# A change to a kernel

A Trainium2 kernel in raw Bass. Each change is traced through the code before it is run; then its result is given, and at the end why.

## The inputs

The reference program's inputs, by name, type and shape:

~~~text
x: float32 [12500, 96]
src: int32 [200000]
dst: int32 [200000]
edge_attr_96: float32 [200000, 96]
L0_gnn_Wq: float32 [96, 96]
L0_gnn_bq: float32 [96]
L0_gnn_Wk: float32 [96, 96]
L0_gnn_bk: float32 [96]
L0_gnn_We: float32 [96, 96]
L0_gnn_be: float32 [96]
L0_gnn_Wv: float32 [96, 96]
L0_gnn_bv: float32 [96]
L1_gnn_Wl: float32 [96, 96]
L1_gnn_bl: float32 [96]
L1_gnn_Wr: float32 [96, 96]
L1_gnn_gamma: float32 [96]
L1_gnn_beta: float32 [96]
~~~

## The kernel

This version passes the check below. Parts that the changes do not touch are left out, as marked.

~~~python
from contextlib import ExitStack
import concourse.bass as bass
from concourse import mybir
F32 = mybir.dt.float32
BF16 = mybir.dt.bfloat16
I32 = mybir.dt.int32
I16 = mybir.dt.int16
ALU = mybir.AluOpType
ACT = mybir.ActivationFunctionType
AX_X = mybir.AxisListType.X
P = 128
HEADS = 8
PARTS = 3
WIN = P // PARTS
ROWS_W = WIN * PARTS
TILES = 4
ROWS = P * TILES
RING = 4
EPS = 1e-5
Z_EPS = 1e-6
CLIP = 5.0
ROUND = 1.5 * 2.0 ** 23
def graph_attention_then_sage_kernel(nc, x, src, dst, edge_attr_t, Wq, bq, Wk, bk, We, be, Wv, bv,
                                     Wl, bl, Wr, gamma, beta, out):
    N, D = x.shape
    E = src.shape[0]
    DH = D // HEADS
    KV = 2 * D
    KVQ = 3 * D
    MSG = D + HEADS
    NB = -(-(-(-E // ROWS)) // RING) * RING
    RINGS = NB // RING
    G = -(-N // ROWS)
    NT = G * TILES
    NPAD = G * ROWS
    FULL = N // P
    REST = N - FULL * P
    USED = -(-N // P)
    LASTB = NB - RING
    STRIDE = (RINGS - 2) // (G - 1)
    BPG = STRIDE * RING
    LATE = RING - 1
    QCH = NB // 4
    WHOLE = E // ROWS
    assert G % 2 == 1 and NB % 4 == 0 and QCH <= P and WHOLE > 3 * QCH and N + WIN <= NPAD and N < 2 ** 15
    assert RINGS - 2 == STRIDE * (G - 1)
    def start_of(b):
        return min(b * ROWS, E - ROWS) if isinstance(b, int) else b * ROWS
    def only_repeats(b):
        return isinstance(b, int) and repeated_partitions(b) == P
    def gathers(k, w, j):
        return w * sum(not only_repeats(b) for b in range(k, NB, RING)) + (j + 1)
    def repeated_partitions(b):
        return min(max(b * ROWS - (E - ROWS), 0), ROWS) // TILES
    kv_tab = nc.dram_tensor("kv_tab", [NPAD, KV], F32, kind="Internal").ap()
    q_tab = nc.dram_tensor("q_tab", [NPAD * PARTS, D], BF16, kind="Internal").ap()
    rel_tab = nc.dram_tensor("rel_tab", [NB, ROWS], I16, kind="Internal").ap()
    h1_tab = nc.dram_tensor("h1_tab", [NPAD, D], F32, kind="Internal").ap()
    def node_rows(table, g):
        return table[bass.ds(g * ROWS, ROWS), :].rearrange("(t p) f -> p t f", p=P)
    def edges(vec, b):
        return vec[bass.ds(start_of(b), ROWS)]
    with ExitStack() as ctx:
        def sb(name, shape, dt=F32):
            return ctx.enter_context(nc.sbuf_tensor(name, shape, dt))
        def sem(name):
            return ctx.enter_context(nc.semaphore(name))
        x_sb = sb("x_sb", [P, NT, D])
# ... lines 69 to 91 left out
        def setup_only(columns):
            taken[0] += columns
            return h_flat[:, taken[0] - columns:taken[0]]
# ... lines 95 to 136 left out
        psum = ctx.enter_context(nc.psum_tensor("psum", [P, 8, 512], F32))
# ... lines 138 to 143 left out
        s_x = sem("s_x")
# ... lines 145 to 166 left out
        s_sum_step = sem("s_sum_step")
# ... lines 168 to 237 left out
        CONSTS = 13
        PADDED, IOTAS, IDENTITY, ONE, ONE_ROWS, CLEARED = 1, 4, 6, 9, 13, 14
        X_FIRST, X_LOADS = 3, 4
        def passes(eng):
            eng.wait_ge(s_base, 1)
            return eng.value_load(passes_i[0:1, 0:1], min_val=1, max_val=N // WIN + 1)
        def base_of(eng, b, w):
            first = eng.value_load(base_i[0:1, bass.ds(b, 1)], min_val=0, max_val=N - 1)
            node = first + w * WIN
            return (node + (node > N) * (N - node)).with_bounds(min_val=0, max_val=N)
        def orderly(eng):
            eng.wait_ge(s_base, 1)
            return eng.value_load(orderly_i[0:1, 0:1], min_val=0, max_val=1)
        def edge_steps(eng, w, step, in_order=None, midway=(), behind=()):
            def one(b, k, j):
                step(b, k, w * NB + b, w * RINGS + j,
                     isinstance(b, int) and b == 0, isinstance(b, int) and b == NB - 1, j)
            def rings(g, i0, i1):
                with eng.Fori(i0, i1) as i:
                    j = i + (g * STRIDE + 1)
                    for k in range(RING):
                        one(j * RING + k, k, j)
            def between(stages, g):
                due = [(late, fn) for late, fn in stages if not (isinstance(g, int) and g < late)]
                if due:
                    with eng.If(in_order == 1):
                        for late, fn in due:
                            fn(g - late)
            def group_rings(g):
                if any(not (isinstance(g, int) and g < late) for late, fn in midway):
                    rings(g, 0, STRIDE // 2)
                    between(midway, g)
                    rings(g, STRIDE // 2, STRIDE)
                else:
                    rings(g, 0, STRIDE)
                between(behind, g)
# ... lines 274 to 304 left out
        def added(g, turns):
            return turns * NB + 2 if turns is not None else g * BPG + (BPG + LATE + 2)
        def node_stages(eng, *stages):
            depth = max(behind for behind, fn in stages)
            start = max(2, depth + depth % 2)
            rounds = (G - start) // 2
            def apart(s):
                for behind, fn in stages:
                    if 0 <= s - behind < G:
                        fn(s - behind, (s - behind) % 2, (s - behind) // 2)
            for s in range(start):
                apart(s)
            with eng.Fori(0, rounds) as r:
                for s in (start, start + 1):
                    for behind, fn in stages:
                        fn(r * 2 + (s - behind), (s - behind) % 2, r + (s - behind) // 2)
            for s in range(start + 2 * rounds, G + depth):
                apart(s)
        def stores(k):
            return 16 * ((G + 1 - k) // 2 + 1)
        def used_rows(g, t):
            return min(max(N - g * ROWS - t * P, 0), P)
        def is_last(g):
            return isinstance(g, int) and g == G - 1
        def group(g):
            return bass.ds(g * TILES, TILES)
        block = ctx.enter_context(nc.Block())
        @block.sync
        def _(sp):
# ... lines 334 to 365 left out
            def store_tables(g, k, j):
                sp.wait_ge(s_kvq_out, g + 3)
                sp.dma_start(node_rows(kv_tab, g), kvq_out[:, k, :, 0:KV]).then_inc(s_kvst[k], 16)
                sp.wait_ge(s_qlow, g + 3)
                sp.dma_start(q_tab[bass.ds(g * ROWS * PARTS, ROWS * PARTS), :]
                             .rearrange("(t p s) f -> p t (s f)", p=P, s=PARTS),
                             q_out[:, k, :, :, :].rearrange("p t s f -> p t (s f)")).then_inc(s_qst[k], 16)
            node_stages(sp, (0, store_tables))
            with sp.Fori(0, passes(sp)) as w:
                def load(b, k, n, turn, first, last, j):
# ... lines 376 to 393 left out
                def load1(b, k, n, turn, first, last, j):
                    if only_repeats(b):
                        return
                    sp.wait_ge(s_agg1, n + 1)
                    sp.dma_start(idx[:, k, :], edges(src, b).rearrange("(p t) -> p t", t=TILES)).then_inc(s_idx1[k], 16)
                def load_own(g):
                    sp.wait_ge(s_h1st, 16 * (G + 1))
                    sp.wait_ge(s_own_ps, g + 1)
                    sp.sem_inc(s_gate, 1)
                    sp.dma_start(normed[:, 0, :, :], node_rows(h1_tab, g)).then_inc(s_own_ld, 16)
                edge_steps(sp, w, load1, in_order, midway=[(0, load_own)])
            other_groups(sp, in_order, [(-1, load_own)])
            def store_out(g, k, j):
                sp.wait_ge(s_o, g + 1)
                if is_last(g):
                    for t in range(TILES):
                        rows = used_rows(g, t)
                        if rows:
                            at = g * ROWS + t * P
                            sp.dma_start(out[at:at + rows, :], h_sb[0:rows, g * TILES + t, :]).then_inc(s_out, 16)
                else:
                    sp.dma_start(node_rows(out, g), h_sb[:, group(g), :]).then_inc(s_out, 16)
            node_stages(sp, (0, store_out))
            sp.wait_ge(s_out, 16 * (G - 1 + USED - (G - 1) * TILES))
        @block.gpsimd
        def _(pool):
            def made(ins, count=[0]):
                ins.then_inc(s_pool, 1)
                count[0] += 1
                pool.wait_ge(s_pool, count[0])
# ... lines 424 to 438 left out
            def third_part(g, k, j):
                pool.wait_ge(s_qmid, g + 1)
                pool.sem_inc(s_gate, 1)
                pool.tensor_tensor(q_out[:, k, :, 2, :], q_rest[:, k, :, :], q_out[:, k, :, 1, :],
                                   ALU.subtract).then_inc(s_qlow, 1)
            node_stages(pool, (0, third_part))
            for k in range(2):
                pool.wait_ge(s_kvst[k], stores(k))
            with pool.Fori(0, passes(pool)) as w:
                def gather(b, k, n, turn, first, last, j):
                    if only_repeats(b):
                        return
                    pool.wait_ge(s_idx[k], gathers(k, w, j) * 16)
                    pool.sem_inc(s_gate, 1)
                    pool.wait_ge(s_msg, n + 1)
                    pool.sem_inc(s_gate, 1)
                    for t in range(TILES):
                        pool.indirect_dma_start(
                            out=kv_slot[k][:, t, :], out_offset=None, in_=kv_tab[:, :],
                            in_offset=bass.IndirectOffsetOnAxis(ap=idx[:, k, t:t + 1], axis=0)).then_inc(s_kv[k], 16)
                edge_steps(pool, w, gather)
            pool.wait_ge(s_acc0, 1)
            for k in range(RING):
                pool.memset(h1_slot[k][:, :, D:D + 1], 1.0).then_inc(s_ones_col, 1)
                pool.wait_ge(s_ones_col, k + 1)
            pool.wait_ge(s_h1st, 16 * (G + 1))
            with pool.Fori(0, passes(pool)) as w:
                def gather1(b, k, n, turn, first, last, j):
                    if only_repeats(b):
                        return
                    pool.wait_ge(s_idx1[k], gathers(k, w, j) * 16)
                    pool.sem_inc(s_gate, 1)
                    for t in range(TILES):
                        pool.indirect_dma_start(
                            out=h1_slot[k][:, t, 0:D], out_offset=None, in_=h1_tab[:, :],
                            in_offset=bass.IndirectOffsetOnAxis(ap=idx[:, k, t:t + 1], axis=0)).then_inc(s_h1g[k], 16)
                edge_steps(pool, w, gather1)
            pool.wait_ge(s_shift, 1)
            def shift(g, k, j):
                rows = h_sb[:, group(g), :]
                pool.wait_ge(s_scaled, g + 1)
                pool.sem_inc(s_gate, 1)
                pool.tensor_tensor(rows, rows, shift_b[:, :].unsqueeze(1).to_broadcast([P, TILES, D]),
                                   ALU.add).then_inc(s_shifted, 1)
            node_stages(pool, (0, shift))
        @block.tensor
        def _(pe):
            pe.wait_ge(s_pool, ONE_ROWS)
            pe.wait_ge(s_diag, 8)
            for c in range(4):
                part = slice(c * QCH, (c + 1) * QCH)
                pe.matmul(bank[2][0:1, part], ones[0:QCH, 0:1], diag_mn[0:QCH, part], start=True, stop=True)
                mm = pe.matmul(bank[3][0:1, part], ones[0:QCH, 0:1], diag_mx[0:QCH, part], start=True, stop=True)
            mm.then_inc(s_bc, 1)
            pe.wait_ge(s_rel_f, 4)
            for c in range(4):
                turned = rel_f[0:QCH, c, :].rearrange("q (p t) -> q t p", t=TILES)
                for t in range(TILES):
                    mm = pe.transpose(bank[4 + c][:, t * QCH:(t + 1) * QCH], turned[:, t, :], ident[0:QCH, 0:QCH])
            mm.then_inc(s_rel_t, 1)
            pe.wait_ge(s_const, 16 * CONSTS)
            pe.transpose(bank[0][0:D, 0:D], wl_in[:, :], ident[0:D, 0:D])
            pe.transpose(bank[0][0:D, P:P + D], wr_in[:, :], ident[0:D, 0:D]).then_inc(s_wt, 1)
            def turn_normed(g, k, j):
                pe.wait_ge(s_normed, g + 1)
                pe.wait_ge(s_kvq_out, g + 1)
                for t in range(TILES):
                    mm = pe.transpose(node_banks[k][0:D, t, KVQ:KVQ + P], normed[:, k, t, :], ident[:, :])
                mm.then_inc(s_ht_ps, 1)
            def project(k, tiles):
                for t in tiles:
                    mm = pe.matmul(node_banks[k][:, t, 0:KVQ], h_t[:, k, t * P:(t + 1) * P], wkvq[:, :],
                                   start=True, stop=True)
                return mm
            def project_most(g, k, j):
                pe.wait_ge(s_ht, g + 3)
                project(k, range(TILES - 1))
            def project_last(g, k, j):
                project(k, [TILES - 1]).then_inc(s_kvq, 1)
            pe.wait_ge(s_wt_sb, 1)
            pe.wait_ge(s_wq, 1)
            pe.wait_ge(s_base, 1)
            node_stages(pe, (1, project_most), (0, turn_normed), (1, project_last))
            pe.wait_ge(s_kvq_out, G + 2)
            turns, in_order = passes(pe), orderly(pe)
            def turn_sums(g):
                pe.wait_ge(s_mst, g + 1)
                pe.wait_ge(s_hout, g + 1)
                for t in range(TILES):
                    mm = pe.transpose(b_node[:, t * MSG:(t + 1) * MSG], acc_stage[0:MSG, t * P:(t + 1) * P],
                                      ident[0:MSG, 0:MSG])
                mm.then_inc(s_mt, 1)
            with pe.Fori(0, turns) as w:
                def aggregate(k, n):
                    pe.wait_ge(s_msg, n + 1 + RING)
                    pe.wait_ge(s_acc, n + 1)
                    for t in range(TILES):
                        mm = pe.matmul(b_agg[k % 2][0:MSG, 0:WIN], msg[:, k % 2, t, :], sel[:, k % 2, t, :],
                                       start=(t == 0), stop=(t == TILES - 1))
                    mm.then_inc(s_agg, 1)
                def step(b, k, n, turn, first, last, j):
                    edge = ea_t[:, k, :].rearrange("c (p t) -> c t p", t=TILES)
                    pe.wait_ge(s_ea[k], (turn + 1) * 16)
                    pe.wait_ge(s_kqe, n + 1)
                    for t in range(TILES):
                        mm = pe.matmul(b_e[k % 2][:, t * D:(t + 1) * D], edge[:, t, :], we[:, :],
                                       start=True, stop=True)
                    mm.then_inc(s_e, 1)
                    pe.wait_ge(s_qwin[k], (turn + 1) * 16)
                    pe.wait_ge(s_sel_t, n + 1)
                    pe.wait_ge(s_kq, n + RING - 1)
                    for t in range(TILES):
                        mm = pe.matmul(b_q[k % 2][:, t * D:(t + 1) * D], sel_t[:, k % 2, t, :], q_win[:, k, :],
                                       start=True, stop=True)
                    mm.then_inc(s_q, 1)
                    if not first:
                        aggregate((k - 1) % RING, n - 1)
                    if last:
                        aggregate(k, n)
                edge_steps(pe, w, step, in_order, midway=[(1, turn_sums)])
            other_groups(pe, in_order, [(0, turn_sums)])
            def own_product(g):
                pe.wait_ge(s_own_ld, g * 16 + 16)
                pe.wait_ge(s_own_t, g + 1)
                for t in range(TILES):
                    mm = pe.transpose(b_own_t[0:D, t * P:(t + 1) * P], normed[:, 0, t, :], ident[:, :])
                mm.then_inc(s_own_ps, 1)
                pe.wait_ge(s_own_t, g + 2)
                pe.wait_ge(s_hh, g + 1)
                for t in range(TILES):
                    mm = pe.matmul(b_own[:, t * D:(t + 1) * D], h_t[:, 0, t * P:(t + 1) * P], wr[:, :],
                                   start=True, stop=True)
                mm.then_inc(s_own_lin, 1)
            def neighbour_product(g):
                pe.wait_ge(s_fst, g + 1)
                pe.wait_ge(s_hh, g + 1)
                for t in range(TILES):
                    mm = pe.matmul(b_neigh[:, t * (D + 1):(t + 1) * (D + 1)], acc_stage[0:D + 1, t * P:(t + 1) * P], wl[:, :],
                                   start=True, stop=True)
                mm.then_inc(s_lin, 1)
                if not is_last(g):
                    with pe.If(g == 0):
                        pe.wait_ge(s_hh, 2)
                        pe.matmul(b_first[:, 0:TILES * D], ones[:, :], h_sb[:, group(0), :], start=True,
                                  stop=True).then_inc(s_first, 1)
            def sum_group(g):
                pe.wait_ge(s_hc, g + 1)
                pe.wait_ge(s_fsq, g + 1)
                if is_last(g):
                    for t in range(TILES):
                        rows = used_rows(g, t)
                        if rows:
                            at = slice(t * D, (t + 1) * D)
                            pe.matmul(b_sum[:, at], ones[0:rows, :], h_sb[0:rows, g * TILES + t, :],
                                      start=False, stop=True, skip_group_check=True)
                            mm = pe.matmul(b_sum_sq[:, at], ones[0:rows, :], node_squares[0:rows, t, :],
                                           start=False, stop=True, skip_group_check=True)
                else:
                    pe.matmul(b_sum[:, 0:TILES * D], ones[:, :], h_sb[:, group(g), :],
                              start=False, stop=False, skip_group_check=True)
                    mm = pe.matmul(b_sum_sq[:, 0:TILES * D], ones[:, :], node_squares, start=False, stop=False,
                                   skip_group_check=True)
                mm.then_inc(s_stat, 1)
            pe.wait_ge(s_ones_col, RING)
            pe.wait_ge(s_zero_ps, 1)
            with pe.Fori(0, turns) as w:
                def step1(b, k, n, turn, first, last, j):
                    if not only_repeats(b):
                        pe.wait_ge(s_h1g[k], gathers(k, w, j) * (16 * TILES))
                    pe.wait_ge(s_sel1, n + 3)
                    pe.wait_ge(s_acc1, n + 1)
                    for t in range(TILES):
                        mm = pe.matmul(b_agg[k % 2][0:D + 1, 0:WIN], h1_slot[k][:, t, :], sel[:, k % 2, t, :],
                                       start=(t == 0), stop=(t == TILES - 1))
                    mm.then_inc(s_agg1, 1)
                edge_steps(pe, w, step1, in_order, midway=[(0, own_product)], behind=[(0, neighbour_product), (1, sum_group)])
            other_groups(pe, in_order, [(-1, own_product), (0, neighbour_product), (1, sum_group)])
        @block.scalar
        def _(act):
            def deviation(k):
                return nc.scalar.activation(node_sq[:, k, :], node_sq[:, k, :], ACT.Sqrt, bias=eps[:, 0:1], scale=1.0 / D)
            act.wait_ge(s_const, 16 * CONSTS)
            nc.scalar.mul(wkvq[:, KV:KVQ], wkvq[:, KV:KVQ], float(DH) ** -0.5).then_inc(s_wq, 1)
            act.wait_ge(s_pool, ONE)
            def root(g, k, j):
                act.wait_ge(s_sqsum, g + 1)
                deviation(k).then_inc(s_std, 1)
            def rows_out(g, k, j):
                act.wait_ge(s_kvq, g + 3)
                act.wait_ge(s_kvst[k], (j + 1) * 16)
                act.wait_ge(s_qrest, g + 1)
                nc.scalar.copy(kvq_out[:, k, :, :], node_banks[k][:, :, 0:KVQ]).then_inc(s_kvq_out, 1)
            def square(g, k, j):
                act.wait_ge(s_cent, g + 1)
                nc.scalar.activation(squares[:, k, :, :], centred[:, k, :, :], ACT.Square).then_inc(s_sq, 1)
            def cut_off(g, k, j):
                act.wait_ge(s_ht_ps, g + 3)
                act.wait_ge(s_kvq, g + 1)
                nc.scalar.activation(h_t[0:D, k, :].rearrange("f (t p) -> f t p", p=P),
                                     node_banks[k][0:D, :, KVQ:KVQ + P], ACT.Relu).then_inc(s_ht, 1)
            def second_part(g, k, j):
                act.wait_ge(s_qrest, g + 3)
                nc.scalar.copy(q_out[:, k, :, 1, :], q_rest[:, k, :, :]).then_inc(s_qmid, 1)
            node_stages(act, (1, root), (3, rows_out), (0, square), (4, second_part), (1, cut_off))
            turns, in_order = passes(act), orderly(act)
            def stage_sums(g, turns=None):
                columns = acc[:, bass.ds(g * ROWS, ROWS)]
                act.wait_ge(s_acc, added(g, turns))
                act.wait_ge(s_mt, g + 1)
                act.sem_inc(s_gate, 1)
                nc.scalar.copy(acc_stage[0:MSG, :], columns).then_inc(s_mst, 1)
                act.wait_ge(s_mst, g + 1)
                act.sem_inc(s_gate, 1)
                nc.scalar.copy(columns, zero[0:MSG, :].to_broadcast([MSG, ROWS])).then_inc(s_clear, 1)
            def normalise(g):
                act.wait_ge(s_msq_step, g * 2 + 2)
                deviation(0).then_inc(s_mstd, 1)
                act.wait_ge(s_mrstd, g + 1)
                act.wait_ge(s_h1st, g * 16 + 16)
                for t in range(TILES):
                    made = nc.scalar.activation(normed[:, 0, t, :], centred[:, 0, t, :], ACT.Relu, scale=node_r[:, 0, t:t + 1])
                made.then_inc(s_h1, 1)
                act.wait_ge(s_h1, g + 2)
                nc.scalar.dma_start(node_rows(h1_tab, g), normed[:, 0, :, :]).then_inc(s_h1st, 16)
            with act.Fori(0, turns) as w:
                def step(b, k, n, turn, first, last, j):
                    act.wait_ge(s_clip, n + 1)
                    act.wait_ge(s_agg, n + 1)
                    nc.scalar.activation(msg[:, k % 2, :, D:MSG], score[:, :].rearrange("p (t h) -> p t h", h=HEADS),
                                         ACT.Exp).then_inc(s_exp, 1)
                edge_steps(act, w, step, in_order, midway=[(2, normalise)], behind=[(0, stage_sums)])
            other_groups(act, in_order, [(0, lambda g: stage_sums(g, turns)), (1, normalise)])
            def own_transposed(g):
                act.wait_ge(s_own_ps, g + 2)
                act.wait_ge(s_own_lin, g + 1)
                nc.scalar.copy(h_t[0:D, 0, :], b_own_t[0:D, :]).then_inc(s_own_t, 1)
            def stage_and_square(g, turns=None):
                act.wait_ge(s_acc1, added(g, turns))
                act.wait_ge(s_lin, g + 1)
                act.sem_inc(s_gate, 1)
                nc.scalar.copy(acc_stage[0:D + 1, :], acc[0:D + 1, bass.ds(g * ROWS, ROWS)]).then_inc(s_fst, 1)
                act.wait_ge(s_hc, g + 1)
                act.wait_ge(s_stat, g + 1)
                act.sem_inc(s_gate, 1)
                nc.scalar.activation(node_squares, h_sb[:, group(g), :], ACT.Square).then_inc(s_fsq, 1)
            with act.Fori(0, turns) as w:
                edge_steps(act, w, lambda b, k, n, turn, first, last, j: None, in_order,
                           midway=[(0, own_transposed)], behind=[(0, stage_and_square)])
            other_groups(act, in_order, [(-1, own_transposed), (0, lambda g: stage_and_square(g, turns))])
            act.wait_ge(s_var, 1)
            nc.scalar.activation(scale_b[:, :], scale_b[:, :], ACT.Sqrt, bias=eps[:, 0:1]).then_inc(s_bstd, 1)
        @block.vector
        def _(dve):
            def per_node(v):
                return v.unsqueeze(2).to_broadcast([P, TILES, D])
            def per_feature(v):
                return v.unsqueeze(1).to_broadcast([P, TILES, D])
            def counted(s_step, before):
                count = [0]
                def step(ins):
                    count[0] += 1
                    ins.then_inc(s_step, 1)
                    dve.wait_ge(s_step, before + count[0])
                return step
            def spread(rows, k, own_step, done):
                own_step(nc.vector.reduce_sum(node_sum[:, k, :], rows, AX_X))
                dve.sem_inc(s_gate, 1)
                nc.vector.scalar_tensor_tensor(out=centred[:, k, :, :], in0=per_node(node_sum[:, k, :]), scalar=-1.0 / D,
                                               in1=rows, op0=ALU.mult, op1=ALU.add).then_inc(done, 1)
            step = counted(s_win_step, 0)
            dve.wait_ge(s_dst_nat, 16 * (2 + NB - WHOLE))
            step(nc.vector.tensor_reduce(col_mn[0:QCH, :], dst_nat[0:QCH, :, :], AX_X, ALU.min))
            step(nc.vector.tensor_reduce(col_mx[0:QCH, :], dst_nat[0:QCH, :, :], AX_X, ALU.max))
            dve.wait_ge(s_pool, IDENTITY)
            for c in range(4):
                for diag, col in ((diag_mn, col_mn), (diag_mx, col_mx)):
                    nc.vector.tensor_scalar(diag[0:QCH, c * QCH:(c + 1) * QCH], ident[0:QCH, 0:QCH], col[0:QCH, c:c + 1],
                                            None, ALU.mult).then_inc(s_diag, 1)
            for c in range(4):
                nc.vector.tensor_scalar(rel_f[0:QCH, c, :], dst_nat[0:QCH, c, :], col_mn[0:QCH, c:c + 1],
                                        None, ALU.subtract).then_inc(s_rel_f, 1)
            dve.wait_ge(s_rel_f, 4)
            nc.vector.tensor_copy(rel_nat[0:QCH, :, :], rel_f[0:QCH, :, :]).then_inc(s_rel, 1)
            step(nc.vector.tensor_copy(iota_p, iota_pi))
            step(nc.vector.tensor_scalar(third, iota_p, (PARTS - 1) / 2.0, 1.0 / PARTS, ALU.subtract, ALU.mult))
            step(nc.vector.tensor_scalar(third, third, ROUND, None, ALU.add))
            step(nc.vector.tensor_scalar(row_node[:, :], third, ROUND, -float(WIN), ALU.subtract, ALU.add))
            nc.vector.tensor_copy(iota_w[:, :], iota_i[:, :])
            dve.wait_ge(s_bc, 1)
            step(nc.vector.tensor_copy(base_r, bank[2][0:1, 0:NB]))
            step(nc.vector.tensor_tensor(span_r, bank[3][0:1, 0:NB], base_r, ALU.subtract))
            step(nc.vector.tensor_reduce(span_m, span_r, AX_X, ALU.max))
            step(nc.vector.tensor_scalar(span_m, span_m, (WIN - 1) / 2.0, 1.0 / WIN, ALU.subtract, ALU.mult))
            step(nc.vector.tensor_scalar(span_m, span_m, ROUND, None, ALU.add))
            step(nc.vector.tensor_scalar(span_m, span_m, ROUND, 1.0, ALU.subtract, ALU.add))
            step(nc.vector.tensor_copy(passes_i[0:1, :], span_m))
            step(nc.vector.tensor_tensor(early[:, LATE:NB], due_i[:, 0:NB - LATE], base_r[:, LATE:NB], ALU.is_gt))
            step(nc.vector.tensor_reduce(early_m, early[:, LATE:NB], AX_X, ALU.max))
            step(nc.vector.tensor_tensor(early_m, early_m, span_m, ALU.add))
            nc.vector.tensor_scalar(orderly_i[0:1, :], early_m, 1.0, None, ALU.is_equal)
            dve.wait_ge(s_rel_t, 1)
            for c in range(4):
                step(nc.vector.tensor_scalar(dst_rel0[:, c * QCH:(c + 1) * QCH, :].rearrange("p q t -> p t q"),
                                             bank[4 + c][:, 0:TILES * QCH].rearrange("p (t q) -> p t q", t=TILES),
                                             float(WIN), None, ALU.add))
            for b in range(WHOLE, NB):
                rep = repeated_partitions(b)
                if rep:
                    step(nc.vector.memset(dst_rel0[0:rep, b, :], -1.0))
            step(nc.vector.tensor_copy(dst_rel[:, :, :], dst_rel0[:, :, :]))
            nc.vector.tensor_copy(base_i[0:1, :], base_r).then_inc(s_base, 1)
            dve.wait_ge(s_wt, 1)
            dve.wait_ge(s_pool, ONE_ROWS)
            nc.vector.tensor_copy(wl[0:D, 0:D], bank[0][0:D, 0:D])
            nc.vector.tensor_copy(wr[0:D, :], bank[0][0:D, P:P + D]).then_inc(s_wt_sb, 1)
            def sum_squares(g, k, j):
                dve.wait_ge(s_sq, g + 1)
                nc.vector.reduce_sum(node_sq[:, k, :], squares[:, k, :, :], AX_X).then_inc(s_sqsum, 1)
            def centre(g, k, j):
                if isinstance(g, int) and g == 0:
                    dve.wait_ge(s_x_first, 16)
                if isinstance(g, int) and g == X_FIRST:
                    dve.wait_ge(s_x, 16 * (X_LOADS + 1))
                spread(x_sb[:, group(g), :], k, counted(s_sum_step, g), s_cent)
            def scale(g, k, j):
                dve.wait_ge(s_std, g + 1)
                counted(s_rstd_step, g)(nc.vector.reciprocal(node_r[:, k, :], node_sq[:, k, :]))
                dve.wait_ge(s_ht_ps, g + 1)
                nc.vector.tensor_tensor(normed[:, k, :, :], centred[:, k, :, :], per_node(node_r[:, k, :]),
                                        ALU.mult).then_inc(s_normed, 1)
            def split_q(g, k, j):
                dve.wait_ge(s_kvq_out, g + 3)
                dve.wait_ge(s_qst[k], (j + 1) * 16)
                dve.sem_inc(s_gate, 1)
                nc.vector.tensor_copy(q_out[:, k, :, 0, :], kvq_out[:, k, :, KV:KVQ]).then_inc(s_qhigh, 1)
                dve.wait_ge(s_qhigh, g + 3)
                dve.wait_ge(s_qlow, g + 1)
                nc.vector.tensor_tensor(q_rest[:, k, :, :], kvq_out[:, k, :, KV:KVQ], q_out[:, k, :, 0, :],
                                        ALU.subtract).then_inc(s_qrest, 1)
            node_stages(dve, (1, sum_squares), (0, centre), (1, scale), (4, split_q))
            def move_windows(done, w, turned):
                nc.vector.tensor_scalar(dst_rel[:, :, :], dst_rel[:, :, :], float(WIN), None,
                                        ALU.subtract).then_inc(done, 1)
                if turned:
                    nc.vector.tensor_scalar(row_node[:, :], row_node[:, :], float(WIN), None, ALU.add).then_inc(done, 1)
                dve.wait_ge(done, (w + 1) * (2 if turned else 1))
            def select(b, k):
                return nc.vector.tensor_tensor(
                    sel[:, k % 2, :, :], iota_w[:, :].unsqueeze(1).to_broadcast([P, TILES, WIN]),
                    dst_rel[:, bass.ds(b, 1), :].rearrange("p a t -> p (a t)").unsqueeze(2).to_broadcast([P, TILES, WIN]),
                    ALU.is_equal)
            def add_sums(b, k, w, n, rows, s_from, credit, s_done):
                at = acc[0:rows, bass.ds(base_of(dve, b, w), WIN)]
                dve.wait_ge(s_from, n + 1 + credit)
                dve.wait_ge(s_done, n + 2)
                dve.sem_inc(s_gate, 1)
                nc.vector.tensor_tensor(at, at, b_agg[k % 2][0:rows, 0:WIN], ALU.add).then_inc(s_done, 1)
            dve.wait_ge(s_pool, CLEARED)
            turns, in_order = passes(dve), orderly(dve)
            def add_means(g):
                sums = b_node[:, 0:TILES * MSG].rearrange("p (t f) -> p t f", f=MSG)
                z = rz[:, 0, :].rearrange("p (t h) -> p t h", h=HEADS)
                heads = lambda v: v.rearrange("p t (h d) -> p t h d", h=HEADS)
                rows = x_sb[:, group(g), :]
                own_step = counted(s_z_step, g * 2)
                dve.wait_ge(s_mt, g + 2)
                own_step(nc.vector.tensor_scalar(z, sums[:, :, D:MSG], Z_EPS, None, ALU.add))
                own_step(nc.vector.reciprocal(z, z))
                nc.vector.tensor_tensor(heads(h_out[:, 0, :, :]), heads(sums[:, :, 0:D]),
                                        z.unsqueeze(3).to_broadcast([P, TILES, HEADS, DH]), ALU.mult).then_inc(s_hout, 1)
                dve.wait_ge(s_hout, g + 2)
                dve.sem_inc(s_gate, 1)
                nc.vector.tensor_tensor(rows, rows, h_out[:, 0, :, :], ALU.add).then_inc(s_res, 1)
            def centre1(g):
                rows = x_sb[:, group(g), :]
                dve.wait_ge(s_res, g + 1)
                dve.wait_ge(s_h1, g + 1)
                dve.sem_inc(s_gate, 1)
                spread(rows, 0, counted(s_msum_step, g), s_mcent)
                dve.wait_ge(s_mcent, g + 1)
                own_step = counted(s_msq_step, g * 2)
                own_step(nc.vector.tensor_tensor(node_squares, centred[:, 0, :, :], centred[:, 0, :, :], ALU.mult))
                nc.vector.reduce_sum(node_sq[:, 0, :], node_squares, AX_X).then_inc(s_msq_step, 1)
            def factors(g):
                dve.wait_ge(s_mstd, g + 1)
                nc.vector.reciprocal(node_r[:, 0, :], node_sq[:, 0, :]).then_inc(s_mrstd, 1)
            with dve.Fori(0, turns) as w:
                move_windows(s_pass, w, True)
                def select_t(b, k, n, turn):
                    dve.wait_ge(s_dstrow[k], (turn + 1) * 16)
                    dve.wait_ge(s_q, n + 1)
                    nc.vector.tensor_scalar(sel_t[:, k % 2, :, :], dst_row[:, k, :].rearrange("w (p t) -> w t p", t=TILES),
                                            row_node[0:ROWS_W, 0:1], None, ALU.is_equal).then_inc(s_sel_t, 1)
                def step(b, k, n, turn, first, last, j):
                    if first:
                        select_t(b, k, n, turn)
                    heads = lambda v: v.rearrange("p t (h d) -> p t h d", h=HEADS)
                    p3 = prod[:, :].rearrange("p (t f) -> p t f", f=D)
                    if not only_repeats(b):
                        dve.wait_ge(s_kv[k], gathers(k, w, j) * (16 * TILES))
                    dve.wait_ge(s_q, n + 3)
                    nc.vector.tensor_tensor(p3, kv_slot[k][:, :, 0:D], b_q[k % 2][:, 0:TILES * D]
                                            .rearrange("p (t f) -> p t f", f=D), ALU.mult).then_inc(s_kq, 1)
                    if not last:
                        select_t(b + 1, (k + 1) % RING, n + 1, turn + (k + 1) // RING)
                    dve.wait_ge(s_e, n + 3)
                    dve.wait_ge(s_kq, n + 1 + RING)
                    nc.vector.tensor_tensor(prod[:, :], prod[:, :], b_e[k % 2][:, 0:TILES * D], ALU.mult).then_inc(s_kqe, 1)
                    dve.wait_ge(s_agg, n + 1)
                    dve.sem_inc(s_gate, 1)
                    select(b, k)
                    dve.wait_ge(s_kqe, n + 3)
                    nc.vector.reduce_sum(score[:, :], prod[:, :].rearrange("p (g d) -> p g d", d=DH), AX_X).then_inc(s_dot, 1)
                    if not first:
                        add_sums(b - 1, (k - 1) % RING, w, n - 1, MSG, s_agg, 2, s_acc)
                    dve.wait_ge(s_dot, n + 1)
                    nc.vector.tensor_scalar(score[:, :], score[:, :], -CLIP, CLIP, ALU.max, ALU.min).then_inc(s_clip, 1)
                    dve.wait_ge(s_exp, n + 1)
                    nc.vector.tensor_tensor(heads(msg[:, k % 2, :, 0:D]), heads(kv_slot[k][:, :, D:KV]),
                                            msg[:, k % 2, :, D:MSG].unsqueeze(3).to_broadcast([P, TILES, HEADS, DH]),
                                            ALU.mult).then_inc(s_msg, 1)
                    if last:
                        add_sums(b, k, w, n, MSG, s_agg, 2, s_acc)
                edge_steps(dve, w, step, in_order, midway=[(1, add_means), (2, factors)], behind=[(1, centre1)])
            dve.wait_ge(s_acc, turns * NB + 2)
            nc.vector.tensor_copy(dst_rel[:, :, :], dst_rel0[:, :, :]).then_inc(s_acc0, 1)
            other_groups(dve, in_order, [(0, add_means), (1, centre1), (1, factors)])
            def second_layer(g):
                rows = h_sb[:, group(g), :]
                products = b_neigh[:, 0:TILES * (D + 1)].rearrange("p (t f) -> p t f", f=D + 1)
                own_step = counted(s_deg_step, g * 2)
                dve.wait_ge(s_lin, g + 2)
                own_step(nc.vector.tensor_scalar(node_sum[:, 0, :].unsqueeze(2), products[:, :, D:D + 1], 1.0, None, ALU.max))
                own_step(nc.vector.reciprocal(node_r[:, 0, :], node_sum[:, 0, :]))
                nc.vector.tensor_tensor(centred[:, 0, :, :], products[:, :, 0:D], per_node(node_r[:, 0, :]),
                                        ALU.mult).then_inc(s_neigh, 1)
                dve.wait_ge(s_neigh, g + 1)
                dve.sem_inc(s_gate, 1)
                nc.vector.tensor_tensor(rows, b_own[:, 0:TILES * D].rearrange("p (t f) -> p t f", f=D), centred[:, 0, :, :],
                                        ALU.add).then_inc(s_hh, 1)
                if not is_last(g):
                    with dve.If(g == 0):
                        first_step = counted(s_first_step, 0)
                        dve.wait_ge(s_first, 1)
                        first_step(nc.vector.reduce_sum(first_mean[:, :], over_tiles(b_first), AX_X))
                        first_step(nc.vector.tensor_scalar(first_mean[:, :], first_mean[:, :], 1.0 / ROWS, None, ALU.mult))
                dve.wait_ge(s_hh, g + 2)
                dve.sem_inc(s_gate, 1)
                nc.vector.tensor_tensor(rows, rows, per_feature(first_mean[:, :]), ALU.subtract).then_inc(s_hc, 1)
            def over_tiles(sums):
                return sums[:, 0:TILES * D].rearrange("p (t f) -> p f t", f=D)
            nc.vector.memset(b_sum[:, 0:TILES * D], 0.0)
            nc.vector.memset(b_sum_sq[:, 0:TILES * D], 0.0).then_inc(s_zero_ps, 1)
            dve.wait_ge(s_clear, G)
            with dve.Fori(0, turns) as w:
                move_windows(s_pass1, w, False)
                def step1(b, k, n, turn, first, last, j):
                    dve.wait_ge(s_agg1, n + 3)
                    dve.sem_inc(s_gate, 1)
                    select(b, k).then_inc(s_sel1, 1)
                    if not first:
                        add_sums(b - 1, (k - 1) % RING, w, n - 1, D + 1, s_agg1, RING, s_acc1)
                    if last:
                        add_sums(b, k, w, n, D + 1, s_agg1, RING, s_acc1)
                edge_steps(dve, w, step1, in_order, behind=[(0, second_layer)])
            other_groups(dve, in_order, [(0, second_layer)])
            step = counted(s_bn_step, 0)
            dve.wait_ge(s_stat, G + 1)
            nc.vector.reduce_sum(mean_b[:, :], over_tiles(b_sum), AX_X)
            step(nc.vector.reduce_sum(scale_b[:, :], over_tiles(b_sum_sq), AX_X))
            step(nc.vector.tensor_scalar(mean_b[:, :], mean_b[:, :], 1.0 / N, None, ALU.mult))
            step(nc.vector.tensor_tensor(mean_sq[:, :], mean_b[:, :], mean_b[:, :], ALU.mult))
            nc.vector.scalar_tensor_tensor(out=scale_b[:, :], in0=scale_b[:, :], scalar=1.0 / N, in1=mean_sq[:, :],
                                           op0=ALU.mult, op1=ALU.subtract).then_inc(s_var, 1)
            dve.wait_ge(s_const, 16 * CONSTS)
            dve.wait_ge(s_bstd, 1)
            step(nc.vector.reciprocal(scale_b[:, :], scale_b[:, :]))
            step(nc.vector.tensor_tensor(scale_b[:, :], scale_b[:, :], gamma_b[:, :], ALU.mult))
            step(nc.vector.tensor_tensor(mean_b[:, :], mean_b[:, :], scale_b[:, :], ALU.mult))
            nc.vector.tensor_tensor(shift_b[:, :], beta_b[:, :], mean_b[:, :], ALU.subtract).then_inc(s_shift, 1)
            def scale_h(g, k, j):
                rows = h_sb[:, group(g), :]
                nc.vector.tensor_tensor(rows, rows, per_feature(scale_b[:, :]), ALU.mult).then_inc(s_scaled, 1)
            def finish(g, k, j):
                rows = h_sb[:, group(g), :]
                dve.wait_ge(s_shifted, g + 1)
                dve.sem_inc(s_gate, 1)
                nc.vector.scalar_tensor_tensor(out=rows, in0=rows, scalar=0.0, in1=x_sb[:, group(g), :],
                                               op0=ALU.max, op1=ALU.add).then_inc(s_o, 1)
            node_stages(dve, (0, scale_h), (2, finish))
_INS = ['x', 'src', 'dst', 'edge_attr_96', 'L0_gnn_Wq', 'L0_gnn_bq', 'L0_gnn_Wk', 'L0_gnn_bk', 'L0_gnn_We', 'L0_gnn_be',
        'L0_gnn_Wv', 'L0_gnn_bv', 'L1_gnn_Wl', 'L1_gnn_bl', 'L1_gnn_Wr', 'L1_gnn_gamma', 'L1_gnn_beta']
def kernel(**inputs):
    import numpy as _np
    import concourse.bacc as _bacc
    from concourse import mybir as _mybir
    from concourse.bass_utils import run_bass_kernel_spmd as _run
    nc = _bacc.Bacc("TRN2", target_bir_lowering=False, num_devices=1)
    arrays, args = {}, []
    for name in _INS:
        a = _np.asarray(inputs[name])
        a = _np.ascontiguousarray(a.T if name == 'edge_attr_96' else a)
        arrays[f"in_{name}_dram"] = a
        args.append(nc.dram_tensor(f"in_{name}_dram", a.shape, _mybir.dt.from_np(a.dtype), kind="ExternalInput").ap())
    out = nc.dram_tensor("out_0_dram", arrays["in_x_dram"].shape, _mybir.dt.float32, kind="ExternalOutput").ap()
    graph_attention_then_sage_kernel(nc, *args, out)
    r = _run(nc, [arrays], core_ids=[0])
    return r.results[0]["out_0_dram"]
~~~

## The check

Each version is built for the chip and then run in the instruction-level simulator with its race detector on. The run must end, and the outputs must be finite and agree with the reference within bounds. A version can fail by a data race, a semaphore race, a deadlock, NaN or inf, wrong values, a read of memory that it has not written, or a refusal by the build. The simulator fills memory that was never written with NaN and refuses most reads of bytes that still belong to an earlier tile.

## Change 1, to the kernel above

~~~diff
--- before.py
+++ after.py
@@ -639,7 +639,7 @@
             def second_part(g, k, j):
                 act.wait_ge(s_qrest, g + 3)
                 nc.scalar.copy(q_out[:, k, :, 1, :], q_rest[:, k, :, :]).then_inc(s_qmid, 1)
-            node_stages(act, (1, root), (3, rows_out), (0, square), (4, second_part), (1, cut_off))
+            node_stages(act, (1, root), (2, rows_out), (0, square), (1, cut_off), (2, second_part))
             turns, in_order = passes(act), orderly(act)
             def stage_sums(g, turns=None):
                 columns = acc[:, bass.ds(g * ROWS, ROWS)]
@@ -775,7 +775,7 @@
                 dve.wait_ge(s_qlow, g + 1)
                 nc.vector.tensor_tensor(q_rest[:, k, :, :], kvq_out[:, k, :, KV:KVQ], q_out[:, k, :, 0, :],
                                         ALU.subtract).then_inc(s_qrest, 1)
-            node_stages(dve, (1, sum_squares), (0, centre), (1, scale), (4, split_q))
+            node_stages(dve, (1, sum_squares), (0, centre), (1, scale), (2, split_q))
             def move_windows(done, w, turned):
                 nc.vector.tensor_scalar(dst_rel[:, :, :], dst_rel[:, :, :], float(WIN), None,
                                         ALU.subtract).then_inc(done, 1)
~~~

### Trace

1. Hunk one: the `node_stages(act, ...)` list takes `rows_out` from 3 to 2 and `second_part` from 4 to 2, and puts `cut_off` before `second_part`. Buffers: `kvq_out`, `node_banks`, `q_out`, `q_rest`, `h_t`. Semaphores: `s_kvq`, `s_kvst`, `s_qrest`, `s_kvq_out`, `s_qmid`, `s_ht`. Hunk two: the `node_stages(dve, ...)` list takes `split_q` from 4 to 2. Buffers: `kvq_out`, `q_out`, `q_rest`. Semaphores: `s_kvq_out`, `s_qst`, `s_gate`, `s_qhigh`, `s_qlow`, `s_qrest`.

2. Does the new ScalarE order close a cycle? Slot s now runs root(s-1), rows_out(s-2), square(s), cut_off(s-1), second_part(s-2). For s=5, rows_out(3) waits `s_kvq, g + 3` = 6. With the credit of 2 that the counts imply, this is project_last(3), in PE slot 4 behind turn_normed(4). That needs `s_normed` 5, scale(4), in VectorE slot 5. scale(4) needs root(4), first in ScalarE slot 5. The other PE input, cut_off(3), is in ScalarE slot 4. turn_normed(4) also needs `s_kvq_out` 5, met by rows_out(2) in slot 4. All lie earlier; no cycle.

3. Does second_part meet split_q at equal depth? second_part(3) waits `s_qrest` 6, which is split_q(3) in VectorE slot 5. split_q(3) waits `s_kvq_out` 6, rows_out(3), earlier in the same ScalarE slot. Between them ScalarE runs square(5), which needs centre(5), and cut_off(4), which needs turn_normed(4). centre(5) and scale(4) precede split_q(3) on VectorE, so the chain goes one way.

4. Can buffers be overwritten too early? rows_out(5) overwrites `kvq_out[:, 1]`; `s_qrest` 6 means split_q(3) finished and `s_kvst[1]` covers store 3. split_q(5) waits `s_qlow` 6, hence third_part(3), which itself waited for second_part(3); `s_qst` covers the q store. turn_normed(5) reuses the banks of group 3 after `s_kvq_out` 6. These waits are per group and do not depend on depth, so the reuse is held.

5. `node_stages` also derives its loop bounds from the depth: `start = max(2, depth + depth % 2)`. On both engines depth falls from 4 to 2, so start falls from 4 to 2. Slots 0 and 1 are unrolled; then `eng.Fori(0, rounds)` with rounds=(G-2)//2 takes slots 2 to G-2; the tail takes G-1, G, G+1. Indices stay right: r=0, s=2, behind 2 gives g=0, k=0, j=r; s=3, behind 1 gives g=2, k=0, j=r+1.

6. Does any stage depend on g being a Python integer? `centre` does: `if isinstance(g, int) and g == 0` waits `s_x_first, 16`, and `if isinstance(g, int) and g == X_FIRST` waits `s_x, 16 * (X_LOADS + 1)`. `X_FIRST` is 3. Before, slots 0 to 3 were unrolled and centre(3) had an integer g, so the wait for 80 was emitted. Now the integer values of g for centre are 0, 1 and, in the tail, G-1. G is odd, so G-1 is even and never 3. For G of 7 or more, g=3 comes at r=0, s=3 as a loop expression, so the test is false and the wait is not built.

7. Does another line order the x loads before this read? The loads are in left-out sync lines; the names and counts show one first load on `s_x_first` and later ones on `s_x`. On VectorE, the printed waits before centre(3) are `s_x_first`, `s_dst_nat`, `s_pool`, `s_bc`, `s_wt` and the group semaphores, none of which counts those loads. The ScalarE and PE bodies never wait on `s_x`; Pool's left-out lines could, but nothing printed shows it. Loads issued earlier need not have landed: the Trainium skill's DMA page says that completion is not FIFO per issuing engine and only the full semaphore count shows the data landed.

8. G=3 would escape, since group 3 would not exist; four further loads beyond three first groups point to a larger G. `spread(x_sb[:, group(3), :], ...)` then reads `x_sb` columns 12 to 15, by `reduce_sum` and by `scalar_tensor_tensor`, beside the DMA writing them.

9. Weighing: the new stage order itself holds. The lost `s_x` wait leaves a VectorE read and DMA writes of `x_sb` unordered, on every schedule. If the load is late, unwritten memory would also be read, but that depends on timing. The expected first report is a data race on `x_sb` from group 3 on.

Verdict before the run: it fails with a data race (chance of passing: 4 in 100).

### Result

The version failed with a data race.

~~~text
RaceCondition: Single-core race (core 0)
READ(x_sb) without proper synchronization with prior op WRITE(x_sb) that updates s_x to 16, but this READ only waited on s_x >= 0.
Prior Instruction I-101 :  SP DMACopy out=[dt.float32@x_sb_set+1152:[[9600, 128], [96, 22], [1, 96]]] in=[dt.float32@in_x_dram_set+147456:[[384, 32], [12288, 22], [1, 384]]] queue=qSPDynamicHW mode=Copy oob_is_err=True cce_op=AluOpType.bypass single_packet=False dst_dge_shape=(262144, 4, 384, 22, 1048576, 32, 0, 1) ant_dge_precooked=False  update:S[s_x]+=16
Current Instruction I-3813 : DVE TensorReduce out=[dt.float32@node_sum_set+4:[[8, 128], [1, 4]]] in=[dt.float32@x_sb_set:R[DVE_tmp_3820][[9600, 128], [96, 4], [1, 96]]] op=AluOpType.add axis=AxisListType.X  update:S[s_sum_step]++1
Prior Instruction Traceback:
  File 
~~~

## Trying a fix

Step 6 found this: `centre` at group 3 is now a loop expression, so its `s_x` wait of 80 is never built. The read `I-3813` waited for 0, against load `I-101`, which starts at column 1152 = 12 * 96, group 3. Loop-built centres must wait too.

~~~diff
--- before.py
+++ after.py
@@ -758,5 +758,5 @@
                 if isinstance(g, int) and g == 0:
                     dve.wait_ge(s_x_first, 16)
-                if isinstance(g, int) and g == X_FIRST:
+                if not isinstance(g, int) or g == X_FIRST:
                     dve.wait_ge(s_x, 16 * (X_LOADS + 1))
                 spread(x_sb[:, group(g), :], k, counted(s_sum_step, g), s_cent)
~~~

Every loop-built `centre` now waits for `s_x` at 80 before reading `x_sb`. The first is group 2, one group earlier than in the original, and the tail groups follow it on VectorE. A deadlock would need a load that waits for work held behind this wait; the left-out load lines are unlikely to do that. The total of 80 is unchanged. The depth-2 order stays, and its chains recount without a cycle, so a hidden second fault is the smaller risk. Chance of passing: 90 in 100.

The patched version passed the check.

The run confirms that the depth-2 order completes once the `s_x` wait is back; it was not run on a chip. The patch cures the fault but waits from group 2, one group early, giving up overlap of the later loads with that `centre`. Waiting for loop groups only when `k == 1` would start at group 3; this is untested. The deadlock forecast guessed at left-out load lines.

## Why change 1 failed

The deciding rule lies in the code: a test on `isinstance(g, int)` is settled while the kernel is built, so the `s_x` wait exists only if `node_stages` unrolls the slot of group 3. `(4, split_q)` set start to 4 and protected these reads; `(2, split_q)` took start to 2.

A chip could be harmed: the Trainium skill's DMA page says that only the full semaphore count shows landed data, and the printed lines hold VectorE back by no other count of these loads. Whether the load would be late was not run.

The trace in hindsight. The verdict was right. Steps 5 and 6 decided it, and both hold. Step 5's bounds recount correctly at G = 25: 11 rounds, slots 2 to 23, tail 24 to 26.

Two lists are short. Step 1 leaves out `s_ht_ps`, on which `cut_off` waits. Step 7's list of VectorE's printed waits before `centre(3)` leaves out `s_win_step`, `s_rel_f` and `s_rel_t`; VectorE and PE instructions raise these, so they do not count the loads either. Step 7 rested partly on left-out sync and Pool lines, and step 8's "four further loads" on the constant's name; the wait itself asks for a count of 80, five increments of 16.

The failing result settles both doubts: `x_sb` has 9600 / 96 = 100 tiles, so G is 25 and group 3 exists, and the checker found no ordering through `s_x` or otherwise. It did not test steps 2 to 4. The patched version does: it keeps the change's stage order and passed with no deadlock and no race on the reused buffers. Step 9's late-load read of unwritten memory was not seen in either run.

To carry over. When a change alters which trips are unrolled, check each wait or other instruction guarded by a build-time test on the index, such as `isinstance(g, int)`, to see whether it is still built for every group that needs it.
